# A change to a kernel

A Trainium2 kernel in raw Bass. Each change is traced through the code before it is run; then its result is given, and at the end why.

## The inputs

From the reference program:

~~~python
kernel_name = 'mk_flamingo_gated_d2_seqx_r2_f53e9f'
~~~

The reference program's inputs, by name, type and shape:

~~~text
x: float32 [8, 512, 512]
ctx_1024: float32 [8, 120, 512]
mask_BxS2_ik0: int32 [8, 120]
g_xattn: float32 [2]
g_ffn: float32 [2]
L0_xattn_W_q: float32 [512, 512]
L0_xattn_W_k: float32 [512, 512]
L0_xattn_W_v: float32 [512, 512]
L0_xattn_W_o: float32 [512, 512]
L0_ffn_Wc: float32 [512, 32, 4]
L0_ffn_bc: float32 [32, 4]
L0_ffn_W1: float32 [32, 4, 512, 32]
L0_ffn_b1: float32 [32, 4, 32]
L0_ffn_W2: float32 [32, 4, 512, 32]
L0_ffn_b2: float32 [32, 4, 512]
L1_xattn_Wq: float32 [512, 512]
L1_xattn_bq: float32 [512]
L1_xattn_Wk: float32 [512, 512]
L1_xattn_bk: float32 [512]
L1_xattn_Wv: float32 [512, 512]
L1_xattn_bv: float32 [512]
L1_xattn_Wo: float32 [512, 512]
L1_xattn_bo: float32 [512]
L1_ffn_W_r: float32 [512, 512]
L1_ffn_W_k: float32 [512, 512]
L1_ffn_W_v: float32 [512, 512]
L1_ffn_mu_r: float32 [512]
L1_ffn_mu_k: float32 [512]
~~~

## The kernel

This version passes the check below. Parts that the changes do not touch are left out, as marked.

~~~python
from collections import namedtuple
from contextlib import ExitStack
import concourse.bass as bass
import numpy as np
from concourse import mybir
ALU = mybir.AluOpType
ACT = mybir.ActivationFunctionType
AX = mybir.AxisListType
F32 = mybir.dt.float32
F32R = mybir.dt.float32r
I32 = mybir.dt.int32
P = 128
B, T, D = 8, 512, 512
S2 = 120
H, DK = 16, 32
C = D // P
NT = T // P
HJ = P // DK
ES, EF, G = 128, 32, 32
NG = B * T // G
GB = T // G
GT = P // G
NTILE = B * NT
EJ = P // EF
EK = ES // EJ
# ... lines 26 to 64 left out
Front = namedtuple("Front", "cleared front_written written groups_read spare_banks banks")
# ... lines 66 to 69 left out
        self.nc, self.here, self.end, self.at = nc, start, end, {}
# ... lines 71 to 101 left out
def three_passes(pe, out, lhs, rhs, ready=None, begun=False):
    for c in range(C):
        if ready is not None:
            ready(c)
        (ah, al), (bh, bl) = lhs(c), rhs(c)
# ... lines 107 to 110 left out
def keys_and_values(nc, sb, sem, bank, ctx_t, weights, biases, mask, mask_t, x, kh_d, kl_d, v_d, norms_d, following):
    N = B * S2
    HALF = N // 2
    NB, NK, NV, NX = 4, 3, 4, 2
# ... lines 115 to 124 left out
    one, ones = sb("kv_one", [P, S2]), sb("kv_ones", [P, S2], F32R)
# ... lines 126 to 148 left out
    KEPT, MEANS, FILLS, RENEW = {7: (0, 1), 8: (2, 3)}, {9: (0, 1), 11: (2, 3)}, {12: 0, 13: 1, 14: 2, 15: 3}, 23
    NORMED, NORMED_HIGH, NORMED_LOW = {16: (0, 1), 18: (2, 3)}, {18: (0, 1), 19: (2, 3)}, {19: (0, 1), 20: (2, 3)}
    QUERY_WEIGHT, QUERY_WEIGHT_LOW, BIAS, NORMED_LATER = 18, 21, 8, 25
    def sync(sp):
# ... lines 153 to 159 left out
        def store_k(lay, u):
            n, (m, half) = 8 * lay + u, tile_of(lay, u)
            rows, cols = slice(m * P, (m + 1) * P), slice(half * HALF, (half + 1) * HALF)
            sp.wait_ge(k_lo, n + 1)
            sp.dma_start(kh_d[lay][rows, cols], f(kh[:, n % NK, :])).then_inc(k_st[n % NK], 16)
            sp.dma_start(kl_d[lay][rows, cols], f(kl[:, n % NK, :])).then_inc(k_st[n % NK], 16)
# ... lines 166 to 284 left out
    def vector(dve):
# ... lines 286 to 326 left out
        for n, (lay, kind, u) in enumerate(units):
# ... lines 328 to 333 left out
            src = own_bank(n)
            following.begin_dve(dve, 2 * n)
            if kind == "k":
# ... lines 337 to 339 left out
                if lay:
                    dve.scalar_tensor_tensor(out=kl[:, k, :], in0=src[:, 0:HALF], scalar=bk[:, u // 2:u // 2 + 1],
                                             in1=f(kh[:, k, :]), op0=ALU.add, op1=ALU.subtract).then_inc(k_lo, 1)
                else:
                    dve.tensor_tensor(kl[:, k, :], src[:, 0:HALF], f(kh[:, k, :]), ALU.subtract).then_inc(k_lo, 1)
# ... lines 345 to 355 left out
            if n in MEANS:
# ... lines 357 to 359 left out
                of = slice(MEANS[n][0], MEANS[n][-1] + 1)
                steps.link(dve.tensor_tensor(mean[:, of], mean[:, of],
# ... lines 362 to 383 left out
    def tensor(pe):
# ... lines 385 to 387 left out
        for n, (lay, kind, u) in enumerate(units):
# ... lines 389 to 391 left out
            if n >= NB:
                was, of, k = units[n - NB]
                pe.wait_ge(v_done if of == "v" else k_lo, 8 * was + k + 1)
# ... lines 395 to 424 left out
class Tiles:
    def __init__(self, nc, before, rooms):
        self.nc, self.rooms, self.places = nc, rooms, {}
        self.before = {name: at for place in before for name, at in place.at.items()}
# ... lines 429 to 431 left out
    def __call__(self, name, shape, dt=F32):
        for of, (skip, size), names in self.rooms:
            if name in names.split():
                if (of, skip) not in self.places:
                    start = self.before[of] + skip
                    self.places[of, skip] = Place(self.nc, start, start + size)
                return self.places[of, skip](name, shape, dt)
    def over(self, name, shape, other, dt=F32):
        return self.nc.alloc_sbuf_tensor_at(name, shape, dt, offset=self.at[other])
class Uses:
    def __init__(self, before, turn, last, after=(), first=None):
        self.before, self.turn, self.last, self.after = before, turn, last, after
        self.first = turn if first is None else first
    def n(self, i, kind, k):
        known = i is None or isinstance(i, int)
# ... lines 447 to 457 left out
def attention(nc, lay, io, early, late, sem, eight, after, front=None, turned_place=None):
    route, merge = lay == 0, lay == 1
# ... lines 460 to 472 left out
    M = Uses(([] if route else ["ln1"]) + ["max"] * 8, ["sum"], ["sum"])
# ... lines 474 to 480 left out
    shapes = dict(
# ... lines 482 to 489 left out
        wcl=([P, C, ES], F32R), bcol=([P, 1], F32), tie=([P, G], F32), lg=([P, T], F32), gmax=([P, GB], F32),
        perm=([P, T], F32), chosen=([P, NT, ES], F32), bq=([P, C], F32), bo=([P, D], F32), b2h=([ES, D], F32R), b2s=([ES, D], F32),
        b2l=([ES, D], F32R), rp=([ES, NT, GT, D], F32), permb=([ES, T], F32R), sums=([S2, H, DK], F32),
# ... lines 493 to 503 left out
    else:
        allot(early, "wqh wql xth xtl rp xn permb b2h b2l bo x qh ql pvs woh wol pr ath atl kbd kl mpick vals pick bc b2s mx "
# ... lines 506 to 520 left out
    else:
        bq, bo, b2h, b2l, b2s, rp, permb, sums = (tile[n] for n in "bq bo b2h b2l b2s rp permb sums".split())
        b2 = early.over(n_("b2"), [ES, D], n_("b2l"))
    blank = xr[:, 0, :] if route else late.over(n_("blank"), [P, C * P], n_("bc"))[:, :]
    picks = blank[:, 0:C * S2].rearrange("p (c s) -> p c s", c=C)
    xn_0 = None if route else late.over(n_("xn_0"), [P, NT, D], n_("ql"))
    names = ("s0", "s1", "s2", "s3", "v", "w", "t", "m")
    bank = dict(zip(names, eight))
    full, free = {k: sem(n_("full_" + k)) for k in names}, {k: sem(n_("free_" + k)) for k in names}
    x_in, x_st = sem(n_("x_in")), sem(n_("x_st"))
    k_in, kbd_in, v_in = sem(n_("k_in")), sem(n_("kbd_in")), sem(n_("v_in"))
    w_in = [sem(n_(f"w_in{i}")) for i in range(3)]
    c_in = sem(n_("c_in"))
    w_hi, w_lo = [sem(n_(f"w_hi{i}")) for i in range(2)], [sem(n_(f"w_lo{i}")) for i in range(2)]
    const = sem(n_("const"))
    e_hi, e_lo, gated = sem(n_("e_hi")), sem(n_("e_lo")), sem(n_("gated"))
    ve_done, rstd_done = sem(n_("ve_done")), sem(n_("rstd_done"))
    xt_hi, q_hi, a_hi, a_lo = (sem(n_(s)) for s in ("xt_hi", "q_hi", "a_hi", "a_lo"))
    dchain, fchain = sem(n_("dchain")), sem(n_("fchain"))
    normed, step = sem(n_("normed")), sem(n_("step"))
    if route:
        xr_in, xn_st, perm_st, chosen_st = (sem(n_(s)) for s in ("xr_in", "xn_st", "perm_st", "chosen_st"))
        centred, scaled, xt_lo = sem(n_("centred")), sem(n_("scaled")), sem(n_("xt_lo"))
        permed, yt_hi = sem(n_("permed")), sem(n_("yt_hi"))
        x_first = [sem(n_(f"x_first{j}")) for j in range(XS - 1)]
        nve_done, nrstd_done, norm_st, nchain = (sem(n_(s)) for s in ("nve_done", "nrstd_done", "norm_st", "nchain"))
    else:
        bo_in = sem(n_("bo_in"))
        bo_gated, bo_added, sums_done = sem(n_("bo_gated")), sem(n_("bo_added")), sem(n_("sums_done"))
        rp_in, permb_in = [sem(n_(f"rp_in{t}")) for t in range(NT)], sem(n_("permb_in"))
        b2_in, rp_biased = sem(n_("b2_in")), sem(n_("rp_biased"))
    last_turn = lambda i: isinstance(i, int) and i == B - 1
    first_turn = lambda i: isinstance(i, int) and i == 0
    next_to_last = lambda i: isinstance(i, int) and i == B - 2
    prior = lambda i: None if first_turn(i) else i - 1
    ahead_by = lambda i, n: not isinstance(i, int) or i < B - n
    def turns(eng, turn, last=1, begin=2 if route else 1):
        for i in range(begin):
            turn(i)
        with eng.Fori(begin, B - last) as i:
            turn(i)
        for i in range(B - last, B):
            turn(i)
    quarter = lambda a, q: a[:, :, q * TQ:(q + 1) * TQ]
    rows = lambda w: w.rearrange("(c p) n -> p c n", p=P)
    tokens = lambda a: a.rearrange("(t p) d -> p t d", p=P)
    def load_x(sp, j, sem_=x_in):
        sp.dma_start(xs[:, place_of(j)], tokens(io["x"][j])).then_inc(sem_, 16)
    def load_turned(sp, j):
        sp.dma_start(xr[:, :, :], rows(io["x_t"][j])).then_inc(xr_in, 16)
        sp.dma_start(mr[:, :], io["norms"][j].rearrange("p a t -> (p a t)").partition_broadcast(P)).then_inc(xr_in, 16)
    def load_keys(sp, j):
        cols = bass.ds(j * S2, S2)
        src = io["kh"].rearrange("(c j p) s -> j p c s", p=DK, j=HJ)
        for a in range(HJ):
            sp.dma_start(f(kbd[a * DK:(a + 1) * DK, :, a * S2:(a + 1) * S2]), src[a][:, :, cols])\
              .then_inc(kbd_in, 16)
        sp.dma_start(f(kl[:, :, :]), rows(io["kl"])[:, :, cols]).then_inc(k_in, 16)
# ... lines 579 to 587 stand in the diff
        sp.dma_start(raw_q[:, :, :], rows(io["wq"])).then_inc(w_in[0], 16)
    def load_output_weight(sp):
        sp.dma_start(raw_o[:, :, :], rows(io["wo"])).then_inc(w_in[1], 16)
    def load_gates(sp):
        sp.dma_start(gate[:, 0:1], io["gate"].partition_broadcast(P)).then_inc(c_in, 16)
        sp.dma_start(gate[:, 1:2], io["gate_before"].partition_broadcast(P)).then_inc(c_in, 16)
    def load_weights(sp):
        load_query_weight(sp)
        sp.dma_start(raw_c[:, :, :], rows(io["wc"])).then_inc(w_in[2], 16)
        load_gates(sp)
        sp.dma_start(bcol[:, :], io["bc"].rearrange("(p a) -> p a", a=1)).then_inc(c_in, 16)
        sp.dma_start(tie[:, :], io["tie"].partition_broadcast(P)).then_inc(c_in, 16)
    def load_first(sp):
        sp.wait_ge(const, 3)
        load_turned(sp, 0)
    def load_first_keys(sp):
        load_keys(sp, 0)
        load_v(sp, 0)
    def load_second(sp):
        sp.wait_ge(xt_lo, C)
        load_turned(sp, 1)
        load_x(sp, 3, x_first[3])
    def spread_rows(pool, steps, q):
        rows_of = blank.rearrange("p (g j i) -> p g j i", g=C, j=HJ)
        for d in range(2):
            steps.link(pool.affine_select(out=rows_of, in_=rows_of, compare_op=ALU.not_equal, fill=1.0,
                                          base=-DK * q - d, pattern=[[-2 * HJ, C], [-2, HJ], [0, DK]],
                                          channel_multiplier=1))
    def row_of_head(pool, steps):
        steps.link(pool.memset(pick[:, :, :], 0.0))
        for d in range(2):
            steps.link(pool.affine_select(out=pick[:, :, :], in_=pick[:, :, :], compare_op=ALU.not_equal, fill=1.0,
                                          base=-d, pattern=[[-2, H], [1, DK]], channel_multiplier=0))
        pool.drain().then_inc(const, 1)
    def constants(pool, n):
        steps = Steps(pool, fchain, CONST_STEPS[n][0] if n in CONST_STEPS else 0)
        if n == 0:
            steps.link(pool.memset(ident[:, :], 0.0))
            steps.link(pool.affine_select(out=ident[:, :], in_=ident[:, :], compare_op=ALU.not_equal, fill=1.0,
                                          base=0, pattern=[[-1, P]], channel_multiplier=1))
            steps.link(pool.memset(mhalf[:, :], -0.5))
            steps.link(pool.memset(mx[:, :, :, :], 0.0))
            pool.drain().then_inc(const, 1)
            steps.link(pool.memset(f(kbd[:, :, :]), 0.0))
            pool.drain().then_inc(const, 1)
            if route:
                steps.link(pool.memset(blank, 0.0))
        if n in (2, 5):
            for q in range(0, 2) if n == 2 else range(2, 4):
                spread_rows(pool, steps, q)
        if n == 8:
            steps.link(pool.tensor_copy(bc[:, :, :], blank.rearrange("p (g n) -> p g n", g=C)))
            steps.link(pool.memset(picks, 0.0))
            for j in range(HJ):
                steps.link(pool.affine_select(out=picks, in_=picks, compare_op=ALU.not_equal, fill=1.0,
# ... lines 643 to 648 left out
    def spread_tables(pool):
# ... lines 650 to 660 left out
        front.groups_read(pool, 3)
# ... lines 662 to 675 left out
        act.wait_ge(w_in[1], 16)
        for c in range(C):
            act.activation(woh[:, c], raw_o[:, c], ACT.Copy).then_inc(w_hi[1], 1)
    def low_parts(eng, i):
        hi, lo, raw = ((wqh, wql, raw_q), (woh, wol, raw_o))[i]
        for c in range(C):
            eng.wait_ge(w_hi[i], c + 1)
            eng.tensor_tensor(lo[:, c], raw[:, c], f(hi[:, c]), ALU.subtract).then_inc(w_lo[i], 1)
    def first_norm(pool, j, cs):
        by_token = mr[:, :].rearrange("q (p a t) -> q a t p", a=2, t=NT)
        mean, rstd_ = by_token[:, 0], by_token[:, 1]
        of = lambda c: xr[:, c].rearrange("q (t p) -> q t p", p=P)
        for c in cs:
            pool.wait_ge(xr_in, 32 * (j + 1))
            pool.tensor_tensor(of(c), of(c), mean, ALU.subtract).then_inc(centred, 1)
        for c in cs:
            pool.wait_ge(centred, C * j + c + 1)
            pool.tensor_tensor(of(c), of(c), rstd_, ALU.mult).then_inc(scaled, 1)
    def first_norm_high(act, j, cs=range(C)):
        for c in cs:
            act.wait_ge(scaled, C * j + c + 1)
            act.activation(xth[:, c], xr[:, c], ACT.Copy).then_inc(xt_hi, 1)
    def first_norm_low(dve, j, cs=range(C)):
        for c in cs:
            dve.wait_ge(xt_hi, C * j + c + 1)
            dve.tensor_tensor(xtl[:, c], xr[:, c], f(xth[:, c]), ALU.subtract).then_inc(xt_lo, 1)
    def max_bank(i, r, t):
        if i is None:
            k, uses = MT[t % 2]
            return k, uses.n(None, "max", 2 * r + t // 2)
        return f"s{t}", S.n(i, "max", r)
    def turned(i, c):
        if i is not None:
            return f"s{c}", S.n(i, "ln1", 0)
        return FOUR[c][0], FOUR[c][1].n(None, "ln1", 0)
    def load_behind(sp, u):
        if u is None:
            sp.wait_ge(front.cleared, 1)
            load_x(sp, 0)
        if u == 5:
            load_perm(sp, 0)
            sp.dma_start(b2[:, :], io["b2"]).then_inc(w_in[2], 16)
            load_gates(sp)
            sp.dma_start(bq[:, :], io["bq"]).then_inc(c_in, 16)
        if u == FRONT_U:
            front.front_written(sp)
            for t in range(NT):
                load_experts(sp, 0, t)
            load_query_weight(sp)
        if u == FRONT_U + 2:
            sp.wait_ge(const, 2)
            load_keys(sp, 0)
            sp.dma_start(bo[:, :], io["bo"].partition_broadcast(P)).then_inc(bo_in, 16)
        if u == EK - 1:
            for k, uses in TW:
                sp.wait_ge(full[k], uses.n(None, "merge", 1) + 1)
            load_perm(sp, 1)
            for t in range(NT):
                load_experts(sp, 1, t)
        if u == 24:
            load_x(sp, 1)
        if u == 28:
            load_v(sp, 0)
    FRONT_U = EK // 4 + 1
    def sync(sp):
        if route:
            for j in range(3):
                load_x(sp, j, x_first[j])
        else:
            for q in range(4):
                front.written(sp, q)
            load_output_weight(sp)
            front.groups_read(sp, 3)
            sp.dma_start(b2s[:, :], io["b2"]).then_inc(b2_in, 16)
        def store_normed(i):
            sp.dma_start(io["xn_out"][:, :, bass.ds((i - 1) * NT, NT), :].rearrange("c p t d -> p c t d"),
                         xn[:, :, :, :]).then_inc(xn_st, 16)
        def store_perm(i):
            sp.wait_ge(permed, i)
            sp.dma_start(io["perm"][:, bass.ds((i - 1) * T, T)], perm[:, :]).then_inc(perm_st, 16)
        def store_chosen(i):
            sp.wait_ge(free["t"], TB.n(i, "chosen", 0) + 1)
            sp.dma_start(io["chosen"][:, bass.ds((i - 1) * NT, NT)], chosen[:, :, :]).then_inc(chosen_st, 16)
        def turn(i):
            last, tail = last_turn(i), route and not first_turn(i)
            ahead = not last and not (isinstance(i, int) and i == B - 2)
            if route and last:
                for k, uses in WV:
                    sp.wait_ge(full[k], uses.n(B - 2, "q", 1) + 1)
                sp.wait_ge(xn_st, 16 * (B - 2))
                sp.wait_ge(chosen_st, 16 * (B - 2))
                sp.wait_ge(x_st, 16 * (B - 3))
                after[0].load_ahead(sp, 0)
            if merge and next_to_last(i):
                sp.wait_ge(full["t"], TB.n(i, "merge", 0) + 1)
                after[0].load_x(sp, 0)
            if merge and last:
                for k, uses in WV:
                    sp.wait_ge(full[k], uses.n(B - 2, "q", 1) + 1)
                sp.wait_ge(x_st, 16 * (B - 2))
                after[0].load_constants(sp)
                after[0].load_weight(sp, 0)
                sp.wait_ge(full["v"], V.n(i, "pv", 3) + 1)
                after[0].load_weight(sp, 1)
                after[0].load_x(sp, 1)
                sp.wait_ge(full["s3"], S.n(i, "bc", 0) + 1)
                after[0].load_weight(sp, 2)
            if tail:
                sp.wait_ge(normed, NT * i)
                store_normed(i)
            if route and ahead:
                sp.wait_ge(xt_lo, C * (i + 2))
                if tail:
                    sp.sem_inc(step, 1)
# ... lines 790 to 845 left out
    def gpsimd(pool):
# ... lines 847 to 858 left out
        def add_experts_bias(j, ts):
            if isinstance(j, int) and j == 2 and 0 in ts:
                pool.wait_ge(b2_in, 16)
            for t in ts:
                pool.wait_ge(rp_in[t], 16 * GT * (j + 1))
                for a in range(GT):
                    pool.tensor_tensor(rp[:, t, a], rp[:, t, a], b2s[:, :], ALU.add).then_inc(rp_biased, 1)
# ... lines 866 to 869 left out
        if merge:
            power(0)
            front.groups_read(pool, 2)
# ... lines 873 to 915 left out
    def scalar(act, step_of=None):
        def turned_high(i, cs):
            for c in cs:
                k, use = turned(i, c)
# ... lines 920 to 935 left out
        def choices_out(i):
            at_once = isinstance(i, int) and i >= B - 1
            act.wait_ge(full["t"], TB.n(i, "chosen", 0) + 1)
            if not at_once and not (isinstance(i, int) and i == 1):
# ... lines 940 to 959 left out
        def turn(i):
# ... lines 961 to 1001 left out
            if merge and first_turn(i):
                for of in (2, 3):
                    front.written(act, of)
# ... lines 1005 to 1026 left out
        def behind(act, p):
            if p == 20:
                act.wait_ge(front.cleared, 1)
# ... lines 1030 to 1055 left out
    def vector(dve, step_of=None):
# ... lines 1057 to 1060 left out
        def variance(steps, count, ins):
# ... lines 1062 to 1066 left out
            if not (isinstance(count, int) and count == 0):
# ... lines 1068 to 1091 left out
        def apply(x, count, to=xn):
            if route and not (isinstance(count, int) and count == 0):
                dve.wait_ge(xn_st, 16 * count)
            dve.wait_ge(rstd_done, count + 1)
            for t in range(NT):
                if route:
                    out, of = to[:, :, t, :], x[:, t, :].rearrange("p (c d) -> p c d", c=C)
                else:
                    out, of = to[:, t, :], x[:, t, :]
                dve.tensor_scalar(out, of, mv[:, t, 0:1], rstd[:, t:t + 1],
# ... lines 1102 to 1112 left out
        def turned_low(i, j, cs):
            for c in cs:
                k, _ = turned(i, c)
# ... lines 1116 to 1123 left out
        def queries(j, ms):
            for m in ms:
                k = WV[m % 2][0]
                dve.wait_ge(q_hi, C * j + m + 1)
                src, dst = bank[k][:, :], ql[:, m]
                if merge:
                    ins = dve.scalar_tensor_tensor(out=dst, in0=src, scalar=bq[:, m:m + 1], in1=f(qh[:, m]),
                                                   op0=ALU.add, op1=ALU.subtract)
                else:
                    ins = dve.tensor_tensor(dst, src, f(qh[:, m]), ALU.subtract)
# ... lines 1134 to 1155 left out
        def behind(dve, p):
            if p == 20:
                dve.wait_ge(front.cleared, 1)
# ... lines 1159 to 1180 left out
            if p == 2 * EK - 1:
# ... lines 1182 to 1186 left out
        def choose(steps, i):
            dve.wait_ge(full["t"], TB.n(i, "logits", 0) + 1)
            grouped = lambda a: a.rearrange("p (n t) -> p n t", t=G)
            dve.scalar_tensor_tensor(out=grouped(lg[:, :]), in0=grouped(bank["t"][:, :]),
                                     scalar=bcol[:, 0:1],
                                     in1=tie[:, :].unsqueeze(1).broadcast_to([P, GB, G]),
# ... lines 1193 to 1195 left out
            if not (isinstance(i, int) and i == 1):
                dve.wait_ge(perm_st, 16 * (i - 1))
            dve.tensor_tensor(grouped(perm[:, :]), grouped(lg[:, :]),
                              gmax[:, :].unsqueeze(2).broadcast_to([P, GB, G]), ALU.is_equal)\
# ... lines 1200 to 1202 left out
        def turn(i):
# ... lines 1204 to 1217 left out
            elif not last:
# ... lines 1219 to 1221 left out
                if first_turn(i):
                    for q in (2, 3):
                        front.written(dve, q)
# ... lines 1225 to 1295 left out
    def tensor(pe, banks_read=None, step_of=None):
        def first_norm(i, cs):
            pe.wait_ge(normed, NT * (1 if i is None else i + 2))
            for c in cs:
                k, use = turned(i, c)
                pe.wait_ge(free[k], use)
                src = xn_0 if i is None else xn
                for t in range(NT):
                    last = pe.transpose(bank[k][:, t * P:(t + 1) * P], src[:, t, c * P:(c + 1) * P],
# ... lines 1305 to 1314 left out
        def first_ready(i):
            def ready(c):
                if route:
                    pe.wait_ge(xt_lo, C * (0 if i is None else i + 1) + c + 1)
                else:
                    k, use = turned(i, c)
# ... lines 1321 to 1347 left out
        def scores(i, j, g):
# ... lines 1349 to 1355 left out
            for n, rhs in enumerate((qh[:, g], ql[:, g], qh[:, g], mt[:, :])):
                if g == 0 and n == 3:
                    pe.wait_ge(free["t"], TB.n(i, "mt", 0) + 1)
                for b in range(HJ):
                    at = slice(b * DK, (b + 1) * DK)
                    lhs = kbd[at, g, b * S2:(b + 1) * S2] if n < 2 else (kl if n == 2 else mpick)[at, g, :]
                    ins = pe.matmul(bank[f"s{b}"][0:S2, :], lhs, rhs[at], start=(n == 0), stop=(n == 3))
                    if n == 3:
                        ins.then_inc(full[f"s{b}"], 1)
        def merge_tile(i, j, t):
# ... lines 1366 to 1371 left out
            if biased:
                pe.wait_ge(rp_biased, GT * (NT * (i - 1) + t + 1))
            else:
                pe.matmul(out[:, :], permb[:, cols], b2h[:, :], start=True, stop=False, skip_group_check=True)
                pe.matmul(out[:, :], permb[:, cols], b2l[:, :], start=False, stop=False, skip_group_check=True)
                pe.wait_ge(rp_in[t], 16 * GT * (j + 1))
            for a in range(GT):
                col = t * P + a * G
                last = pe.matmul(out[a * G:(a + 1) * G, :], f(permb[:, col:col + G]), rp[:, t, a, :],
                                 start=biased, stop=True, skip_group_check=True)
            last.then_inc(full[k], 1)
        def behind(pe, p):
            if p == 20:
                pe.wait_ge(front.cleared, 1)
            if p == MERGE_AT:
                pe.wait_ge(e_lo, 1)
                front.spare_banks(pe)
# ... lines 1389 to 1405 left out
            if p == 2 * EK - 1:
                pe.wait_ge(const, 4)
                front.banks(pe)
# ... lines 1409 to 1589 left out
def experts(nc, sb, sem, eight, io, behind):
    XQ = NTILE // 4
    WG, WE = EK // 4, 4 * EJ
    SETS, TS = NTILE // 4, 4
    RB, RO, KS, RW = 6, 4, 8, 4
    NQ = NG // 4
    EARLY = 2
    EW, GS = ES // WG, NG // SETS
# ... lines 1598 to 1602 left out
    gt = sb["late"]("e_gt", [P, WG, WG, EW, GS])
    w2_rest = sb["late"]("e_w2", [P, 4 * KS * D + 8])
    xc = [sb["late"]("e_xc0", [P, NTILE, P]), sb["tables"]("e_xc1", [P, NTILE, P])]
    w1, b1 = sb["late"]("e_w1", [P, RW, WE, EF]), sb["late"]("e_b1", [P, EK])
    inner = sb["tables"]("e_inner", [P, EK, NG])
    chosen = sb["weights"]("e_chosen", [P, NTILE, ES])
    ring = [x[:, :, :].rearrange("p n d -> p (n d)").rearrange("p (q e d) -> p q e d", e=EJ, d=D) for x in (chosen, xc[1])]
    by_step = lambda a: a.rearrange("p (k d) -> p k d", d=D)
    turned = lambda c: c % 2 == 1
    w2 = [by_step(xc[0][:, :, :].rearrange("p n d -> p (n d)"))] + \
        [by_step(w2_rest[:, g * KS * D:(g + 1) * KS * D]) for g in range(3)]
    gbank, hbank = [eight[i] for i in (0, 1, 2, 3, 4, 7)], [eight[i] for i in (5, 6)]
# ... lines 1615 to 1629 left out
    def slot(u):
        return ring[u % RO // 2][:, u % 2]
    def round_of(u):
        if u < EK // 4:
            return 0, u
        return 1 + (u - EK // 4) % 3, (u - EK // 4) // 3
    def result_on_act(p, q):
        return q == 0 or (p >= MERGE_AT and (p % 2 == 1 or MERGE_AT < p <= NORM_AT))
    def result_bank(p, q):
        b = 2 * (p % 2) + q
        return b, uses(b, SETS * C) + p // 2
    def load_tokens(sp, c, q):
        tiles = slice(q * XQ, (q + 1) * XQ)
        sp.dma_start(xc[c % 2][:, tiles], io["xn"][c, :, tiles]).then_inc(x_in[c % 2][q], 16)
    def load_choices(sp, q):
        tiles = slice(q * XQ, (q + 1) * XQ)
        sp.dma_start(chosen[:, tiles], io["chosen"][:, tiles]).then_inc(chosen_in[q], 16)
    def load_w1(sp, r):
        c, w = r // WG, r % WG
        sp.dma_start(w1[:, r % RW], io["w1"][c * P:(c + 1) * P, w * WE * EF:(w + 1) * WE * EF].rearrange(
            "p (e f) -> p e f", f=EF)).then_inc(w1_in[r % RW], 16)
    def load_w2(sp, g, q):
        sp.dma_start(w2[g][:, q:q + 1], io["w2"].rearrange("(g k p) d -> g p k d", p=P, k=KS)[g][:, q:q + 1])\
          .then_inc(w2_in[g], 16)
    def load_ahead(sp, part):
        if part == 0:
            for q in range(3):
                load_tokens(sp, 0, q)
                load_choices(sp, q)
            sp.dma_start(b1[:, :], io["b1"]).then_inc(b1_in, 16)
            for r in range(RW):
                load_w1(sp, r)
        elif part == 1:
            tiles = slice(NTILE - 2 * NT, NTILE - NT)
            sp.dma_start(xc[0][:, tiles], io["xn"][0, :, tiles]).then_inc(x_in[0][3], 16)
        else:
            for q in range(4):
                load_tokens(sp, 1, q)
    def sync(sp):
        for c in range(C):
            for s in range(SETS):
                for a in range(4):
                    b, n = use(SETS * c + s, a)
                    sp.wait_ge(g_full[b], n + 1)
                if c:
                    sp.wait_ge(h_full[s % 2], (SETS * (c - 1) + s) // 2 + 1)
                    load_w1(sp, WG * (c - 1) + s + RW)
                if c == 1 and s < 4:
                    load_tokens(sp, 2, s)
                if c == 1 and s % 2:
                    load_tokens(sp, 3, s // 2)
                for n in W2_AT.get((c, s), ()):
                    load_w2(sp, *divmod(n, KS))
                if c == C - 1 and s == 4:
                    behind[0].load(sp, None)
        for s in range(WG - RW):
            sp.wait_ge(h_full[s % 2], (SETS * (C - 1) + s) // 2 + 1)
            load_w1(sp, WG * (C - 1) + s + RW)
        for u in range(EK):
            for p in (2 * u, 2 * u + 1):
                for q in range(2):
# ... lines 1691 to 1697 stand in the diff
        for q in range(RO):
            sp.wait_ge(out_st[q], 16 * (EK // 4 // RO))
    def written(eng, q):
        eng.wait_ge(out_st[q], 16 * (EK // RO))
    def gathered(c, s, a):
        b, _ = use(SETS * c + s, a)
        ts = slice(TS * a, TS * (a + 1))
        dst = gt[:, :, s, :, ts] if turned(c) else gt[:, s, :, :, ts]
        return dst, gbank[b][:, :].rearrange("p (t w e) -> p w e t", t=TS, w=WG)
    def block_read(eng, c, s):
        if c:
            eng.wait_ge(h_full[s % 2], (WG * (c - 1) + s) // 2 + 1)
    def evict_act(act, c, s, banks):
        block_read(act, c, s)
        for a in banks:
            b, n = use(SETS * c + s, a)
            act.wait_ge(g_full[b], n + 1)
            dst, src = gathered(c, s, a)
            act.activation(dst, src, ACT.Copy).then_inc(g_free[b], 1)
    def evict_dve(dve, c, s, banks):
        block_read(dve, c, s)
        for a in banks:
            b, n = use(SETS * c + s, a)
            dve.wait_ge(g_full[b], n + 1)
            dst, src = gathered(c, s, a)
            dve.tensor_copy(dst, src).then_inc(g_free[b], 1)
    def scalar(act):
        def results(p):
            u = p // 2
            if p % 2 == 0 and u >= RO:
                act.wait_ge(out_st[u % RO], 16 * (u // RO))
            for q in range(2):
                if result_on_act(p, q):
                    b, n = result_bank(p, q)
                    act.wait_ge(g_full[b], n + 1)
                    act.activation(slot(u)[:, 2 * (p % 2) + q], gbank[b][:, :], ACT.Copy).then_inc(g_free[b], 1)
            behind[0].act(act, p)
        for c in range(1, C):
            for s in range(SETS):
                evict_act(act, c, s, [a for a in range(4) if on_act(s, a)])
        for w in range(WG):
            part = inner[:, 4 * w:4 * w + 4, :]
            act.wait_ge(h_free[w % 2], (WG * (C - 1) + w) // 2 + 1)
            act.activation(part, part, ACT.Relu).then_inc(relued, 1)
            if w >= EARLY:
                results(2 * (w - EARLY))
                results(2 * (w - EARLY) + 1)
        for p in range(2 * (WG - EARLY), 2 * EK):
            results(p)
    def vector(dve):
        def results(p):
            u = p // 2
            if p % 2 == 0 and u >= RO:
                dve.wait_ge(out_st[u % RO], 16 * (u // RO))
            for q in range(2):
                if not result_on_act(p, q):
                    b, n = result_bank(p, q)
                    dve.wait_ge(g_full[b], n + 1)
                    dve.tensor_copy(slot(u)[:, 2 * (p % 2) + q], gbank[b][:, :]).then_inc(g_free[b], 1)
            behind[0].dve(dve, p)
        def add(c, w):
            part = inner[:, 4 * w:4 * w + 4, :]
            dve.wait_ge(h_full[w % 2], (WG * c + w) // 2 + 1)
            src = hbank[w % 2][:, :].rearrange("p (k n) -> p k n", n=NG)
            if c == 0:
                before = b1[:, 4 * w:4 * w + 4].unsqueeze(2).broadcast_to([P, 4, NG])
                if w == 0:
                    dve.wait_ge(b1_in, 16)
            else:
                before = part
            dve.tensor_tensor(part, src, before, ALU.add).then_inc(h_free[w % 2], 1)
        for c in range(1, C + 1):
            for s in range(SETS):
                add(c - 1, s)
                if c < C:
                    evict_dve(dve, c, s, [a for a in range(4) if not on_act(s, a)])
                if c == C and s >= EARLY:
                    results(2 * (s - EARLY))
                    results(2 * (s - EARLY) + 1)
        for p in range(2 * (WG - EARLY), 2 * EK):
            results(p)
    def emptied(pe, c, s):
        for a in range(4):
            b, n = use(SETS * c + s, a)
            pe.wait_ge(g_free[b], n + 1)
    def gather(pe, c, s, tokens=None):
        if c == 0 and s % 2 == 0 and s < SETS - 2:
            pe.wait_ge(chosen_in[s // 2], 16)
        if s % 2 == 0:
            pe.wait_ge(x_in[c % 2][s // 2], 16 * (c // 2 + 1))
        for a in range(4):
            b, n = use(SETS * c + s, a)
            pe.wait_ge(g_free[b], n)
        for t in range(TS):
            for a in range(4):
                rows = slice(a * G, (a + 1) * G)
                b, _ = use(SETS * c + s, a)
                lhs = xc[c % 2][rows, TS * s + t, :] if tokens is None else tokens[rows, 0, t, :]
                ins = pe.matmul(gbank[b][:, t * ES:(t + 1) * ES], lhs,
                                chosen[rows, TS * s + t, :], start=True, stop=True)
                if t == TS - 1:
                    ins.then_inc(g_full[b], 1)
    def tensor(pe):
        def hidden(c, w):
            if w == 0:
                for b in range(RB):
                    pe.wait_ge(g_free[b], uses(b, SETS * (c + 1)))
            r = WG * c + w
            pe.wait_ge(w1_in[r % RW], 16 * (r // RW + 1))
            pe.wait_ge(h_free[w % 2], (WG * c + w) // 2)
            for b in range(4):
                for a in range(EJ):
                    e = EJ * b + a
                    rhs = gt[:, w, :, e, :] if turned(c) else gt[:, :, w, e, :]
                    out = hbank[w % 2][a * EF:(a + 1) * EF, b * NG:(b + 1) * NG].rearrange("p (s g) -> p s g", g=GS)
                    ins = pe.matmul(out, w1[:, r % RW, b * EJ + a, :], rhs, start=True, stop=True,
                                    skip_group_check=True)
            ins.then_inc(h_full[w % 2], 1)
        def results(p):
            h, n = round_of(p // 2)
            if h == 0 and p % 2 == 0:
                pe.wait_ge(relued, n + 1)
                if n % 2 == 0:
                    pe.wait_ge(w2_in[n // 2], 16 * KS)
            for q in range(2):
                b, use_of = result_bank(p, q)
                pe.wait_ge(g_free[b], use_of)
            for c in range(4):
# ... lines 1826 to 1832 stand in the diff
            behind[0].pe(pe, p)
        for c in range(1, C + 1):
            if c < C:
                gather(pe, c, 0)
            for s in range(SETS):
                hidden(c - 1, s)
                if c < C and s:
                    gather(pe, c, s)
                if c == C and s >= EARLY:
                    results(2 * (s - EARLY))
                    results(2 * (s - EARLY) + 1)
        for p in range(2 * (WG - EARLY), 2 * EK):
            results(p)
    def clear(pool, numbers):
        b, n = use(2 * SETS, 0)
        pool.wait_ge(g_full[b], n + 1)
        pool.sem_clear(numbers)
        pool.drain().then_inc(cleared, 1)
        pool.wait_ge(relued, WG)
    def groups_read(pool, number):
        last = max(u for u in range(EK) if round_of(u)[1] < 2 * number)
        b, n = result_bank(2 * last + 1, 1)
        pool.wait_ge(g_full[b], n + 1)
    def spare_banks(pe):
        for b in (4, 5):
            pe.wait_ge(g_free[b], uses(b, SETS * C))
        for w in range(2):
            pe.wait_ge(h_free[w], WG * C // 2)
    def banks(pe):
        for q in range(2):
            for p in (2 * EK - 2, 2 * EK - 1):
                b, n = result_bank(p, q)
                pe.wait_ge(g_free[b], n + 1)
    return Engines(sync, gpsimd=clear, scalar=scalar, vector=vector, tensor=tensor), \
        Begun(load_ahead, gather, emptied, evict_act, evict_dve, on_act, chosen), \
        Front(cleared, front_written, written, groups_read, spare_banks, banks)
def feed_forward(nc, tile, sem, eight, ident, mhalf, io):
    BANK = dict(f_k0=0, f_k1=1, f_v0=2, f_v1=3, f_t0=6, f_t1=5, f_r0=7, f_r1=4)
    TURN_BANK = ("f_t0", "f_t1", "f_v0", "f_v1")
    def turned(i, c):
        if i is None:
            return TURN_BANK[c % 2], c // 2
        return TURN_BANK[c], i + 2 if c < 2 else 3 * i + 1
    def out_use(i, t):
        return 3 * i + 1 + t // 2 + (0 if last_turn(i) else 1)
    last_turn = lambda i: isinstance(i, int) and i == B - 1
    HALVES = slice(0, D // 2), slice(D // 2, D)
    half_bank = lambda h: ("f_v1", out_use(B - 1, NT - 1)) if h == 0 else ("f_t0", B + 1)
    wh, wl = ([tile(f"f_{n}{i}", [P, C, D], F32R) for i in range(3)] for n in ("wh", "wl"))
    raws = [tile.over(f"f_raw{i}", [P, C, D], f"f_wl{i}") for i in range(3)]
    mu, gate = tile("f_mu", [P, 2, C]), tile("f_gate", [P, 1])
    x4 = tile("f_x4", [P, 4, NT, D])
    xn = tile("f_xn", [P, NT, D])
    stats, mv = tile("f_stats", [P, NT, 6]), tile("f_mv", [P, NT, 2])
    mark = tile("f_mark", [P, 1])
# ... lines 1888 to 1895 left out
    full, free = {k: sem(k + "_full") for k in BANK}, {k: sem(k + "_free") for k in BANK}
# ... lines 1897 to 1937 left out
    def transposed(act, i, chunks=range(C)):
        for c in chunks:
            k, use = turned(i, c)
# ... lines 1941 to 1962 left out
    def mixes(dve, steps, i, j, a, chunks=range(C)):
        for c in chunks:
            if a == 0:
                k, use = turned(i, c)
# ... lines 1967 to 1984 left out
    def transposes(pe, i, chunks=range(C)):
        pe.wait_ge(xn_done, NT * (1 if i is None else i + 2))
        for c in chunks:
            k, use = turned(i, c)
# ... lines 1989 to 1995 left out
    def sync(sp):
        def turn(i):
            if not isinstance(i, int):
# ... lines 1999 to 2032 left out
    def scalar(act):
        def turn(i):
# ... lines 2035 to 2046 left out
            if not last_turn(i):
                transposed(act, i)
                if isinstance(i, int) and i == 0:
# ... lines 2050 to 2065 left out
    def vector(dve):
# ... lines 2067 to 2070 left out
        def turn(i):
# ... lines 2072 to 2081 left out
            if not last_turn(i):
                mixes(dve, steps, i, i + 1, 0)
                if isinstance(i, int) and i == 0:
# ... lines 2085 to 2108 left out
                if t == 0 and not last_turn(i):
                    mixes(dve, steps, i, i + 1, 1, (2, 3))
        TURN = LN_STEPS + C
        turn(0)
        with dve.Fori(1, B - 1) as i:
            turn(i)
        turn(B - 1)
    def tensor(pe, banks_read):
        pe.wait_ge(w_lo[0], C)
        def turn(i):
            pe.wait_ge(mix_lo[0], C * (i + 1))
            for m in range(C):
                cols = slice(m * P, (m + 1) * P)
                pe.wait_ge(free[f"f_k{m % 2}"], 2 * i + m // 2)
                three_passes(pe, bank[f"f_k{m % 2}"][:, :], lambda c: (wh[0][:, c, cols], wl[0][:, c, cols]),
                             lambda c: (xm[0][0][:, c], xm[0][1][:, c])).then_inc(full[f"f_k{m % 2}"], 1)
            banks_read(pe)
            if not last_turn(i):
                transposes(pe, i)
            pe.wait_ge(w_lo[1], C)
            pe.wait_ge(mix_lo[1], C * (i + 1))
            for t in range(NT):
                cols = slice(t * P, (t + 1) * P)
                pe.wait_ge(free[f"f_r{t % 2}"], 2 * i + t // 2)
                three_passes(pe, bank[f"f_r{t % 2}"][:, :], lambda c: (xm[1][0][:, c, cols], xm[1][1][:, c, cols]),
                             lambda c: (wh[1][:, c], wl[1][:, c])).then_inc(full[f"f_r{t % 2}"], 1)
            pe.wait_ge(w_lo[2], C)
            pe.wait_ge(k_lo, C * (i + 1))
            for t in range(NT):
                cols = slice(t * P, (t + 1) * P)
                if last_turn(i) and t == NT - 1:
                    for h, of in enumerate(HALVES):
                        k, use = half_bank(h)
                        pe.wait_ge(free[k], use)
                        three_passes(pe, bank[k][:, 0:D // 2], lambda c: (kh[:, c, cols], kl[:, c, cols]),
                                     lambda c: (wh[2][:, c, of], wl[2][:, c, of])).then_inc(full[k], 1)
                    break
                pe.wait_ge(free[f"f_v{t % 2}"], out_use(i, t))
                three_passes(pe, bank[f"f_v{t % 2}"][:, :], lambda c: (kh[:, c, cols], kl[:, c, cols]),
                             lambda c: (wh[2][:, c], wl[2][:, c])).then_inc(full[f"f_v{t % 2}"], 1)
        with pe.Fori(0, B - 1) as i:
            turn(i)
        turn(B - 1)
    return Engines(sync, gpsimd, scalar, vector, tensor), \
        Prepared(load_x, load_weight, load_constants, high_parts, low_parts, tanh_gate, power, first_token, mixes_low,
                 transposed, mixes_high, stats_first, variance_first, norm_first, mixes_first, transposes, banks_back)
def build(nc, a, out):
    def dram(name, shape, dt=F32):
        return nc.dram_tensor(name, shape, dt).ap()
    N = B * S2
    kh_d = [dram(f"s_kh{i}", (D, N)) for i in range(2)]
    kl_d = [dram(f"s_kl{i}", (D, N)) for i in range(2)]
    v_d = [dram(f"s_v{i}", (N, D + 1)) for i in range(2)]
    x1_d, x3_d, xn_d = dram("s_x1", (B, T, D)), dram("s_x3", (B, T, D)), dram("s_xn", (C, P, NTILE, P))
# ... lines 2163 to 2169 stand in the diff
    second = dict(x=x1_d, wq=a["q1"], wo=a["o1"], gate=a["g_xattn"][1:2], gate_before=a["g_ffn"][0:1],
                  bq=a["bq"], bo=a["bo"], kh=kh_d[1], kl=kl_d[1], v=v_d[1], x_out=x3_d, perm=perm_d, rp=rp_d,
                  b2=a["b2"])
    third = dict(w=[a["wk"], a["wr"], a["wv"]], mu=[a["mu_k"], a["mu_r"]], gate=a["g_ffn"][1:2], x=x3_d, out=out)
    with ExitStack() as ctx:
        eight = [ctx.enter_context(nc.psum_tensor(f"b{i}", [P, 512], F32)) for i in range(8)]
        sem = Semaphores(nc)
        base, split, top = nc.sbuf_base, nc.sbuf_base + EARLY_BYTES, nc.sbuf_top
        WQ = 4 * 2 * C * D
        spaces = dict(late=Place(nc, split, top), weights=Place(nc, base, split), tables=Place(nc, base + 32 + WQ, split))
        behind, later = [], []
        ex, begun, front = experts(nc, spaces, sem, eight, dict(
            chosen=chosen_d, xn=xn_d, w1=a["w1"], b1=a["b1"], w2=a["w2"],
            rp=rp_d), behind)
        mine = len(sem.held)
        l0, ahead = attention(nc, 0, first, Place(nc, base, split), Place(nc, split, top), sem, eight, [begun],
                              turned_place=Place(nc, top - 4 * KB - 32, top))
        kv, banks_read = keys_and_values(nc, Place(nc, split, top), sem, eight, a["ctx_t"],
                                         [a["k0"], a["v0"], a["k1"], a["v1"]], [a["bk"], a["bv"]], a["mask"],
                                         a["mask_t"], a["x"], kh_d, kl_d, v_d, norms_d, ahead)
        numbers = sem.passed(mine, len(sem.held))
        tiles = Tiles(nc, spaces.values(), SECOND_ROOMS)
        l1, banks_free, ident, mhalf, prologue = attention(nc, 1, second, tiles, tiles, sem, eight, later, front)
        behind.append(prologue)
        last_tiles = Tiles(nc, [*spaces.values(), *tiles.places.values()], FFN_ROOMS)
        ffn, prepared = feed_forward(nc, last_tiles, sem, eight, ident, mhalf, third)
        later.append(prepared)
        with nc.Block() as block:
            @block.sync
            def _(sp):
                kv.sync(sp)
                l0.sync(sp)
                ex.sync(sp)
                l1.sync(sp)
                ffn.sync(sp)
            @block.gpsimd
            def _(pool):
                kv.gpsimd(pool)
                l0.gpsimd(pool)
                ex.gpsimd(pool, numbers)
                l1.gpsimd(pool)
                ffn.gpsimd(pool)
            @block.scalar
            def _(act):
                kv.scalar(act)
                l0.scalar(act)
                ex.scalar(act)
                l1.scalar(act)
                ffn.scalar(act)
            @block.vector
            def _(dve):
                kv.vector(dve)
                l0.vector(dve)
                ex.vector(dve)
# ... lines 2224 to 2234 left out
def kernel(**inputs):
# ... lines 2236 to 2240 left out
    arrays = dict(
# ... lines 2242 to 2245 left out
        w1=by_use(g["L0_ffn_W1"]).transpose(1, 0, 2).reshape(D, ES * EF),
        b1=by_use(g["L0_ffn_b1"]).reshape(EK, P).T,
        w2=by_use(g["L0_ffn_W2"]).transpose(0, 2, 1).reshape(ES * EF, D),
# ... lines 2249 to 2263 left out
~~~

## The check

Each version is built for the chip and then run in the instruction-level simulator with its race detector on. The run must end, and the outputs must be finite and agree with the reference within bounds. A version can fail by a data race, a semaphore race, a deadlock, NaN or inf, wrong values, a read of memory that it has not written, or a refusal by the build. The simulator fills memory that was never written with NaN and refuses most reads of bytes that still belong to an earlier tile.

## Change 1, to the kernel above

~~~diff
--- before.py
+++ after.py
@@ -579,9 +579,10 @@
     def load_v(sp, j):
         sp.dma_start(v[:, :], io["v"][bass.ds(j * S2, S2), :]).then_inc(v_in, 16)
     def load_experts(sp, j, t):
-        src = io["rp"].rearrange("u c j (a t) s d -> (u c) s j t a d", a=GT)
+        of = 0 if isinstance(j, int) and j < B // 2 else 1
+        src = io["rp"][:, :, 0:4 * EJ * D].rearrange("u (c a t j) (h s d) -> (u c) s h j t a d", c=4, a=GT, t=NT, s=EJ, d=D)
         for a in range(GT):
-            sp.dma_start(rp[:, t, a:a + 1], src[:, :, bass.ds(j, 1), t, a]).then_inc(rp_in[t], 16)
+            sp.dma_start(rp[:, t, a:a + 1], src[:, :, bass.ds(j - B // 2 * of, 1), of, t, a]).then_inc(rp_in[t], 16)
     def load_perm(sp, j):
         sp.dma_start(f(permb[:, :]), io["perm"][:, bass.ds(j * T, T)]).then_inc(permb_in, 16)
     def load_query_weight(sp):
@@ -1691,7 +1692,7 @@
                     b, n = result_bank(p, q)
                     sp.wait_ge(g_free[b], n + 1)
             h, n = round_of(u)
-            sp.dma_start(io["rp"][n, :, 2 * h:2 * h + 2].rearrange("c j g e d -> c (j g) e d"), slot(u))\
+            sp.dma_start(io["rp"][n, :, h * EJ * D:(h + 1) * EJ * D], slot(u).rearrange("p e d -> p (e d)"))\
               .then_inc(out_st[u % RO], 16)
             behind[0].load(sp, u)
     def front_written(sp):
@@ -1826,7 +1827,8 @@
                 for q in range(2):
                     a, k = 2 * (p % 2) + q, 4 * n + c
                     rows, (b, _) = slice(a * EF, (a + 1) * EF), result_bank(p, q)
-                    ins = pe.matmul(gbank[b][c * NQ:(c + 1) * NQ, :], inner[rows, k, h * NQ:(h + 1) * NQ],
+                    lhs = inner[rows, k, :].rearrange("p (j h g) -> p g j h", j=2, h=4)[:, :, :, h]
+                    ins = pe.matmul(gbank[b][c * NQ:(c + 1) * NQ, :], lhs,
                                     w2[k // KS][rows, k % KS, :], start=True, stop=True, skip_group_check=True)
                     if c == 3:
                         ins.then_inc(g_full[b], 1)
@@ -2163,7 +2165,7 @@
     norms_d = dram("s_norms", (B, P, 2, NT))
     perm_d = dram("s_perm", (ES, B * T))
     chosen_d = dram("s_chosen", (P, NTILE, ES))
-    rp_d = dram("s_rp", (EK // 4, 4, B, GB, EJ, D))
+    rp_d = dram("s_rp", (EK // 4, P, 4 * EJ * D + 2 * D))
     first = dict(x=a["x"], x_t=a["x_t"], norms=norms_d, wq=a["q0"], wo=a["o0"], gate=a["g_xattn"][0:1],
                  gate_before=a["g_ffn"][0:1], wc=a["wc"], bc=a["bc"], tie=a["tie"], kh=kh_d[0], kl=kl_d[0],
                  v=v_d[0], x_out=x1_d, xn_out=xn_d, perm=perm_d, chosen=chosen_d)
~~~

### Trace

1. Hunks in order.
   - `load_experts` re-indexes DRAM `rp`: batch splits into `of` (high half) and `j - B // 2 * of`. Tile `rp` and `rp_in[t]` keep their roles.
   - The store in the experts `sync` writes `io["rp"][n, :, h * EJ * D:(h + 1) * EJ * D]`, still on `out_st[u % RO]`.
   - The matmul `lhs` takes `inner` columns as (g, j) for fixed h. Banks are unchanged.
   - `rp_d` becomes (8, 128, 9216).

2. Is the new operand legal? `inner[rows, k, :]` holds 128 columns, split as j=2, h=4, g=16. Selecting h gives [32, 16, 2] with steps 1 and 64, hence 32 stationary columns and 32 output rows `c*32..c*32+31`. Partitions stay in dim 0. Reads outside the old 32-column slice are covered by `relued`, since each Relu runs on `inner[:, 4 * w:4 * w + 4, :]` over all NG columns. This closes.

3. Do the layouts agree? An `inner` column is batch*16 + a*4 + t, from `gathered` with `TS * a`. Column j*64 + h*16 + g is therefore batch 4j+h. Slot row is c*32 + (a*4+t)*2 + j, and the load splits rows as `(c a t j)` with c=4, a=4, t=4, j=2: equal. Free offset h*2048 + e*512 + d matches `(h s d)`. Batch 5 gives j=1, h=1: `of`=1, ds(1). Integer indices agree. Merging `(u c)` also works: the u stride is 128*9216, four times the c stride of 32*9216.

4. Which round now holds each batch? Formerly round h held batches 2h and 2h+1, so batches 0 and 1 both came from round 0. Now round h holds h and h+4. Batch 0 is in round 0, batch 1 in round 1. `round_of(u)` gives round 0 for u=0..7. Round 1 is u=8, 11, 14, 17, 20, 23, 26, 29, with n=0..7.

5. Batch 0 load: at `u == FRONT_U` = 9, `front.front_written(sp)` comes first. Its body is the wait on `out_st[q], 16 * (EK // 4 // RO)` = 32, two stores per slot for q=0..3. That covers exactly u=0..7, and batch 0 needs only those. Closed.

6. Batch 1 load: at `u == EK - 1` = 31, `load_behind` waits `full[k]` for the TW merges, then calls `load_perm(sp, 1)` and `load_experts(sp, 1, t)`. With j=1, `of`=0 and h=1, it reads columns 2048..4095 of all n, n=7 included. Those bytes for n=7 are stored by u=29 with an increment on `out_st[1]`. Does anything before the load wait for that eighth store?

7. Slot reuse comes first. ACT and DVE wait `out_st[u % RO], 16 * (u // RO)`. For u=30 that is `out_st[2]` ≥ 112, covering u=26. For u=31 it is `out_st[3]` ≥ 112, covering u=27. The last wait on slot 1 is u=29's own, `out_st[1]` ≥ 112, covering u=25. No u=33 exists, so the store of u=29 has no reuse wait.

8. SP's `g_free` waits at u=30 and u=31 show that results were copied into slots, not that u=29's store landed. The TW `full` waits concern batch 0's merge, whose rows came from round 0; PE's printed merge waits are on `rp_in` and `rp_biased`, not u=29's store. The full-count wait is `written`, 16 * 8 = 128. On SP it stands in `l1.sync` through `front.written(sp, q)`, after `ex.sync` and so after this load.

9. Does the shared SP queue order them? The Trainium skill's DMA page says that two DMAs on one engine or queue are not ordered in completion, and that a dependent read needs the earlier DMA's completion semaphore. The u=29 store writes n=7, all rows, columns 2048..4095, and the batch 1 load reads those addresses with only issue order between. Before the change batch 1 lay in round 0 and the count of 32 covered it; now it does not. This is an unordered DRAM write and read.

10. Symbolic j: `isinstance(j, int)` false selects `of`=1. For symbolic j=3 the index `j - B // 2 * of` would be -1, outside the h dimension, whereas `of`=0 and index 3 (offset 6144) is right. `turns` defaults to begin=1 for the merge layer, but the sync call and its lookahead are left out, so this remains a possible second fault.

11. Weighing: the permutation, store and matmul operand agree. The batch 1 load at u=31 lacks a wait on u=29's store on every schedule and precedes any in-loop load. The possible symbolic fault rests on unseen lines and ranks behind it. The forecast is a reported data race on DRAM `s_rp`.

Verdict before the run: it fails with a data race (chance of passing: 8 in 100).

### Result

The version was refused by the build.

~~~text
AssertionError: matmul: the stationary operand (lhsT) lowers to [[4096, 32], [1, 16], [64, 2]], which must be a [K, M] pattern with exactly one free dimension (got 3 dims including the partition dim); slice or rearrange lhsT so its free dims merge (the compiler back end: "RHS AP can only have one free dimension")
  line 2228, in build: @block.tensor
  line 2232, in _: ex.tensor(pe)
  line 1844, in tensor: results(2 * (s - EARLY))
  line 1831, in results: ins = pe.matmul(gbank[b][c * NQ:(c + 1) * NQ, :], lhs,
~~~

## Trying a fix

The build refuses `lhsT` lowered to [[4096, 32], [1, 16], [64, 2]]: 32 partitions, then two free dimensions, which step 2 wrongly passed as legal. For fixed `h` the change's `lhs` line takes `inner` columns j*64 + h*16 + g; steps 1 and 64 cannot merge. A repair can place those 32 columns side by side, in (g, j) order. Splitting by j would start outputs at partition 16, so `hidden` permutes instead: its PSUM output and moving operand may have several free dimensions, and bias, addition and Relu keep column order.

A further slip: `load_experts(sp, 1, t)` lacks a wait on u=29's store (steps 6 to 9); step 10's doubt about symbolic j stays open. `front.written(sp, 1)` waits for 128; a row pair of 16384 elements plus pad makes every batch offset j*2048.

~~~diff
--- before.py
+++ after.py
@@ -580,8 +580,7 @@
         sp.dma_start(v[:, :], io["v"][bass.ds(j * S2, S2), :]).then_inc(v_in, 16)
     def load_experts(sp, j, t):
-        of = 0 if isinstance(j, int) and j < B // 2 else 1
-        src = io["rp"][:, :, 0:4 * EJ * D].rearrange("u (c a t j) (h s d) -> (u c) s h j t a d", c=4, a=GT, t=NT, s=EJ, d=D)
+        src = io["rp"][:, :, 0:B * EJ * D].rearrange("u (c a t) (j s d) -> (u c) s j t a d", c=4, a=GT, t=NT, s=EJ, d=D)
         for a in range(GT):
-            sp.dma_start(rp[:, t, a:a + 1], src[:, :, bass.ds(j - B // 2 * of, 1), of, t, a]).then_inc(rp_in[t], 16)
+            sp.dma_start(rp[:, t, a:a + 1], src[:, :, bass.ds(j, 1), t, a]).then_inc(rp_in[t], 16)
     def load_perm(sp, j):
         sp.dma_start(f(permb[:, :]), io["perm"][:, bass.ds(j * T, T)]).then_inc(permb_in, 16)
@@ -732,4 +731,5 @@
                 sp.wait_ge(full[k], uses.n(None, "merge", 1) + 1)
             load_perm(sp, 1)
+            front.written(sp, 1)
             for t in range(NT):
                 load_experts(sp, 1, t)
@@ -1693,5 +1693,6 @@
                     sp.wait_ge(g_free[b], n + 1)
             h, n = round_of(u)
-            sp.dma_start(io["rp"][n, :, h * EJ * D:(h + 1) * EJ * D], slot(u).rearrange("p e d -> p (e d)"))\
+            dst = io["rp"][n, :, 0:B * EJ * D].rearrange("g (j h x) -> g j h x", j=2, h=4)[:, :, h]
+            sp.dma_start(dst, slot(u).rearrange("p e d -> p (e d)"))\
               .then_inc(out_st[u % RO], 16)
             behind[0].load(sp, u)
@@ -1810,6 +1811,6 @@
                 for a in range(EJ):
                     e = EJ * b + a
-                    rhs = gt[:, w, :, e, :] if turned(c) else gt[:, :, w, e, :]
-                    out = hbank[w % 2][a * EF:(a + 1) * EF, b * NG:(b + 1) * NG].rearrange("p (s g) -> p s g", g=GS)
+                    rhs = (gt[:, w, :, e, :] if turned(c) else gt[:, :, w, e, :]).rearrange("p (j h) g -> p j h g", j=2)
+                    out = hbank[w % 2][a * EF:(a + 1) * EF, b * NG:(b + 1) * NG].rearrange("p (h g j) -> p j h g", g=GS, j=2)
                     ins = pe.matmul(out, w1[:, r % RW, b * EJ + a, :], rhs, start=True, stop=True,
                                     skip_group_check=True)
@@ -1828,6 +1829,5 @@
                     a, k = 2 * (p % 2) + q, 4 * n + c
                     rows, (b, _) = slice(a * EF, (a + 1) * EF), result_bank(p, q)
-                    lhs = inner[rows, k, :].rearrange("p (j h g) -> p g j h", j=2, h=4)[:, :, :, h]
-                    ins = pe.matmul(gbank[b][c * NQ:(c + 1) * NQ, :], lhs,
+                    ins = pe.matmul(gbank[b][c * NQ:(c + 1) * NQ, :], inner[rows, k, h * NQ:(h + 1) * NQ],
                                     w2[k // KS][rows, k % KS, :], start=True, stop=True, skip_group_check=True)
                     if c == 3:
@@ -2166,5 +2166,5 @@
     perm_d = dram("s_perm", (ES, B * T))
     chosen_d = dram("s_chosen", (P, NTILE, ES))
-    rp_d = dram("s_rp", (EK // 4, P, 4 * EJ * D + 2 * D))
+    rp_d = dram("s_rp", (EK // 4, P // 2, B * EJ * D + 2 * D))
     first = dict(x=a["x"], x_t=a["x_t"], norms=norms_d, wq=a["q0"], wo=a["o0"], gate=a["g_xattn"][0:1],
                  gate_before=a["g_ffn"][0:1], wc=a["wc"], bc=a["bc"], tie=a["tie"], kh=kh_d[0], kl=kl_d[0],
~~~

The stationary operand is again 32 adjacent columns. `hidden` puts batch 4j+h, group g at h*32 + g*2 + j, which is the slot row within its 32; store and load then agree at batch offset j*2048, for integer and symbolic j. The wait for 128 closes the batch 1 race. The new risks are the build's view of a strided matmul output with split dimensions and of a [64, 2, 2048] store against 128 slot partitions; the earlier store also split partitions differently. Chance of passing: 77 in 100.

The patched version passed the check.

The run confirms that the patched version builds and passes, though it was not run on a chip. The patch cures the refusal for the check and keeps the pairing of batches h and h+4. The wait for 128 and the new row-pair layout were not tested alone, and the layout answers a doubt about symbolic j that rests on left-out lines. It gives up part of the padding: 1024 elements per row pair, not per row.

## Why change 1 failed

The deciding rule comes from the message: the stationary operand is a `[K, M]` pattern with exactly one free dimension after lowering. In the lowered order j is the inner dimension with step 64 and count 2, so g could merge with it only at step 128; its step is 1. The old slice `h * NQ:(h + 1) * NQ` was one contiguous run, which protected these lines. The race that steps 6 to 9 trace has its own rule, which the DMA page gives: a DMA that reads what an earlier one wrote is issued after a wait for that DMA's full completion count.

On a chip. The build refuses this version, so no program exists and nothing reaches a chip.

The trace in hindsight. Step 2 went wrong. It found "[32, 16, 2] with steps 1 and 64, hence 32 stationary columns" and closed. It assumed that 32 columns in total were enough and never asked whether `lhsT` may have two free dims. The printed code gave a hint: the old slice and `w1[:, r % RW, b * EJ + a, :]` leave one free dim, while multi-dim patterns stand on moving operands and outputs. That is a hint, not the rule.

Steps 6 to 9 describe a second fault, which no run showed because the build stopped first. Their counts hold: n=7 of round 1 is u=29, and in the printed lines `out_st[1]` was awaited only to 112 before that load. The patched version waits for 128 before `load_experts(sp, 1, t)`. Step 11 carried the error of step 2 on when it passed the matmul operand again, and so it forecast this race, though a build refusal comes before any run.

Step 10 rightly left its doubt about symbolic j below 4 open. The patched version has no `of` line, so its pass does not show whether that doubt was a fault.

To carry over. When a change permutes the columns of a matmul's stationary operand, write its lowered [step, count] pairs and check that the free dims merge into one. Counting the columns is not enough, and such a refusal comes before any race in the same version.
